# A change to a kernel

A Trainium2 kernel in raw Bass. Each change is traced through the code before it is run; then its result is given, and at the end why.

## The inputs

The reference program's inputs, by name, type and shape:

~~~text
x: float32 [8, 256, 128]
cond_64: float32 [8, 64]
mask_BxS_bf1: bool [8, 256]
L0_cond_g_norm: float32 [128]
L0_cond_Wq: float32 [128, 1024]
L0_cond_Wkv: float32 [128, 128]
L0_cond_q_scale: float32 [64]
L0_cond_k_scale: float32 [64]
L0_cond_null_attn_bias: float32 [16]
L0_cond_w0: float32 [1, 128]
L0_cond_b0: float32 [128]
L0_cond_g0: float32 [128]
L0_cond_w1: float32 [128, 128]
L0_cond_b1: float32 [128]
L0_cond_g1: float32 [128]
L0_cond_w2: float32 [128, 16]
L0_cond_b2: float32 [16]
L0_cond_Wout: float32 [1024, 128]
L0_cond_g_out: float32 [128]
L0_ffn_clip_x: float32 [1]
L0_ffn_clip_down: float32 [1]
L0_ffn_w_gate: float32 [352, 128]
L0_ffn_w_up: float32 [352, 128]
L0_ffn_w_down: float32 [128, 352]
~~~

## The kernel

This version passes the check below. Parts that the changes do not touch are left out, as marked.

~~~python
from contextlib import ExitStack
import concourse.bass as bass
from concourse import mybir
F32 = mybir.dt.float32
F32R = mybir.dt.float32r
BF16 = mybir.dt.bfloat16
I8 = mybir.dt.int8
I32 = mybir.dt.int32
U8 = mybir.dt.uint8
U16 = mybir.dt.uint16
ALU = mybir.AluOpType
ACT = mybir.ActivationFunctionType
AX = mybir.AxisListType
P = 128
B, N, C = 8, 256, 128
H, D = 16, 64
HP = H // 2
I = 352
# ... lines 19 to 25 left out
KEYS1 = N + 2
KEYS0 = P + 1
KEYS = KEYS1 + KEYS0 + 1
BW = N + 2
TABW = N + P - 1
L_EXP, L_RECIP, L_NORM, L_TRANS, L_EVAC, L_VAL, L_OUT = 1, 2, 2, 5, 6, 8, 9
Q_FIRST = 4
Q_SQUARE, Q_POWER, Q_NORMALISE, Q_TRANS, Q_SPLIT = 1, 2, 3, 4, 5
FLUSH = 16
class Step:
    def __init__(self, b, parity, h, kind="loop"):
        self.b, self.parity, self.h, self.kind = b, parity, h, kind
        self.live = kind != "flush"
        self.next = (b + 1, 1 - parity) if kind in ("loop", "first") else None
        self.prev = (b - 1, 1 - parity) if kind != "first" else None
    def head(self, lag):
        h = self.h - lag
        if h >= 0:
            return (self.b * H + h, self.parity, h) if self.live else None
        return ((self.b - 1) * H + h + H, 1 - self.parity, h + H) if self.kind != "first" else None
    def quarter(self, lag):
        h = self.h - lag - Q_FIRST
        if h % 4 or not (self.next if h >= 0 else self.kind in ("loop", "last")):
            return None
        n, parity = self.next if h >= 0 else (self.b, self.parity)
        q = h % H // 4
        return 4 * n + q, q, parity
    def pair(self, lag):
        h = self.h - lag
        return self.b * HP + h // 2 if h >= 0 else (self.b - 1) * HP + (h + H) // 2
# ... lines 56 to 58 left out
def over_batches(eng, step):
    for h in range(H):
        step(Step(0, 0, h, "first"))
    with eng.Fori(0, (B - 2) // 2) as i:
        for h in range(H):
            step(Step(2 * i + 1, 1, h))
        for h in range(H):
            step(Step(2 * i + 2, 0, h))
    for h in range(H):
        step(Step(B - 1, 1, h, "last"))
    for h in range(FLUSH):
        step(Step(B, 0, h, "flush"))
def build(nc, x, cond, mask, g_norm, Wq, Wkv, q_scale, k_scale, null_bias, w0, b0, g0, w1, b1, g1, w2, b2,
          Wout, g_out, clip_x, clip_down, w_gate, w_up, w_down, out):
    table_dram = nc.dram_tensor("relative_table", [H, TABW], F32, kind="Internal")
    with ExitStack() as ctx:
# ... lines 75 to 78 left out
        prob = sb("prob", [P, 2, H, KEYS])
        early = prob[:, 1, :, :].rearrange("p h k -> p (h k)")
        wq = early[:, 0:H * D]
        hid, hidn = (early[:, at:at + 2 * C].rearrange("p (t c) -> p t c", t=2) for at in (H * D, H * D + 2 * C))
        late = prob[:, 0, :, :].rearrange("p h k -> p (h k)")
        wrow = late[:, 0:3 * IT * P].rearrange("p (k t c) -> p k t c", k=3, t=IT)
        ident = sb("ident", [P, P])
        identb = sb("identb", [P, P], BF16)
        neghalf = sb("neghalf", [P, 16])
        X = sb("X", [P, 2 * B, C])
        gcol = sb("gcol", [P, 1])
        wqh = sb("wqh", [P, H * D], F32R)
        wql = sb("wql", [P, H * D], F32R)
        wkv = sb("wkv", [P, 2 * D])
        wout = sb("wout", [P, HP, C])
        gout = sb("gout", [P, 1])
# ... lines 95 to 99 left out
        vnull = sb("vnull", [P, HP, H])
        unull = sb("unull", [H, C])
        nb = sb("nb", [P, H])
        mask_u = sb("mask_u", [1, B * N], U8)
        mask_min = sb("mask_min", [1, 1], I32)
        mrow = sb("mrow", [P, B, KEYS], BF16)
        ones_row = sb("ones_row", [P, P], BF16)
        bias = sb("bias", [P, H, BW])
        w0b, b0b, g0b, b1b, g1b = (sb(n, [P, C]) for n in ("w0b", "b0b", "g0b", "b1b", "g1b"))
        w1s = sb("w1s", [P, C])
        w2s = sb("w2s", [P, H])
        b2c = sb("b2c", [H, 1])
        pos_i = sb("pos_i", [P, 2], I32)
        pos = sb("pos", [P, 2])
        hidT = sb("hidT", [P, N])
        table = sb("table", [H, TABW])
# ... lines 116 to 130 left out
        xn = sb("xn", [P, 2, C])
        xTh = [sb(f"xTh{i}", [P, N], F32R) for i in range(2)]
        xTl = [sb(f"xTl{i}", [P, N], F32R) for i in range(2)]
        xTr = sb("xTr", [P, N])
        kv = sb("kv", [P, 2, 2 * D])
# ... lines 136 to 139 left out
        kz = sb("kz", [P, 2, P])
        kT = [sb(f"kT{i}", [P, KEYS1]) for i in range(2)]
# ... lines 142 to 145 left out
        qT = [sb(f"qT{i}", [P, HP, N]) for i in range(2)]
        score = sb("score", [P, 4, KEYS])
        negmax = sb("negmax", [P, 2, H, 2])
        rowsum = sb("rowsum", [P, 2, H, 2])
        rrow = sb("rrow", [P, 2, H, 2])
        pT = sb("pT", [P, 4, 3 * P])
        oT = sb("oT", [P, 2, HP, N])
        pnT = sb("pnT", [H, N])
        ost = sb("ost", [P, 2, 6])
        omv = sb("omv", [P, 2, 2])
        ors = sb("ors", [P, 2])
        yn = sb("yn", [P, 2, C])
        yT = sb("yT", [P, B * N])
        ymax = sb("ymax", [P, B])
# ... lines 160 to 163 left out
        spare_o = oT[:, :, :, :].rearrange("p a k n -> p (a k n)")
        words = B * N // 4
# ... lines 166 to 173 left out
        spare = prob[:, :, :, :].rearrange("p a h k -> p (a h k)")
        hT = spare[:, 0:IT * B * N].rearrange("p (f n) -> p f n", f=IT)
        res = spare[:, IT * B * N:(IT + 1) * B * N].rearrange("p (t c) -> p t c", c=C)
        hmax = sb("hmax", [P, 4 * IT])
        last_gate, last_up = (spare[:, IT * B * N + 1024 * a:IT * B * N + 1024 * (a + 1)]
                              .rearrange("p (a n) -> p a n", a=2) for a in range(2))
        sds = sb("sds", [P, C])
# ... lines 181 to 190 stand in the diff
        ld_x0, ld_x, ld_proj, ld_mlp0, ld_mlp, ld_rows, ld_misc, ld_wout, ld_ffn = (sem(n) for n in (
            "ld_x0", "ld_x", "ld_proj", "ld_mlp0", "ld_mlp", "ld_rows", "ld_misc", "ld_wout", "ld_ffn"))
        table_out, stored = sem("table_out"), sem("stored")
        ld_bias = [sem(f"ld_bias{k}") for k in range(4)]
        consts = sem("consts")
# ... lines 196 to 204 left out
        xT_done, xT_ready, xT_low, kv_done, kv_ready = (sem(n) for n in (
            "xT_done", "xT_ready", "xT_low", "kv_done", "kv_ready"))
        w_pad, unull_done, unull_ready, vnull_ready, sig_exp = (sem(n) for n in (
            "w_pad", "unull_done", "unull_ready", "vnull_ready", "sig_exp"))
        wq_high, wq_low, ld_w1 = sem("wq_high"), sem("wq_low"), sem("ld_w1")
        k_n2, k_clamp, k_rk, kz_ready, kT_done, kT_ready = (sem(n) for n in (
            "k_n2", "k_clamp", "k_rk", "kz_ready", "kT_done", "kT_ready"))
        q_done, q_sq, q_n2, q_clamp, q_rq, q_norm, qT_done, qT_ready = (sem(n) for n in (
            "q_done", "q_sq", "q_n2", "q_clamp", "q_rq", "q_norm", "qT_done", "qT_ready"))
        s_done, scored, exped, inverted, normed = (sem(n) for n in (
            "s_done", "scored", "exped", "inverted", "normed"))
        pT_done, pT_ready, o_done, oT_ready = (sem(n) for n in ("pT_done", "pT_ready", "o_done", "oT_ready"))
        n_done, n_ready, y_done, y_stat, y_aggr, y_eps, y_rstd, y_norm, yT_done, yT_ready, y_max = (sem(n) for n in (
            "n_done", "n_ready", "y_done", "y_stat", "y_aggr", "y_eps", "y_rstd", "y_norm", "yT_done", "yT_ready",
# ... lines 219 to 234 left out
        def _(sp):
# ... lines 236 to 240 left out
            for dst, src in ((gcol[:, :], col(g_norm)), (wkv[:, :], Wkv), (wq[:, :], Wq),
# ... lines 242 to 247 left out
            for k in range(4):
                for blk in range(2):
                    toeplitz = bass.AP(table_dram, 4 * k * TABW + blk * P, [[1, P], [TABW, 4], [1, P]])
                    sp.dma_start(bias[:, 4 * k:4 * k + 4, blk * (P + 1) + 1:(blk + 1) * (P + 1)], toeplitz)\
                      .then_inc(ld_bias[k], 16)
            for dst, src in ((vcol[0:D, :], col(cond[1])), (vcol[D:P, :], col(cond[1])), (gout[:, :], col(g_out)),
# ... lines 254 to 270 left out
        def _(pool):
            pool.memset(ident[:, :], 0.0).then_inc(consts, 1)
# ... lines 273 to 275 left out
            pool.affine_select(out=ident[:, :], in_=ident[:, :], compare_op=ALU.not_equal, fill=1.0, base=0,
# ... lines 277 to 282 left out
            def power(src, dst, n, width, before, clamped, done, eps):
                before()
                if eps:
                    pool.tensor_scalar(src, src, EPS, 1.0, ALU.add, ALU.mult).then_inc(clamped, 1)
# ... lines 287 to 299 left out
            def y_power(m):
                power(omv[:, :, 1], ors[:, :], m, 2, lambda: held(pool, y_aggr, 2 * (m + 1), pool_passed),
# ... lines 302 to 310 left out
            mlp_power(1)
            pool.dma_start(wout[:, :, :], Wout.rearrange("(k p) c -> p k c", p=P)).then_inc(ld_wout, 16)
            k_power(0)
            pool.wait_ge(ld_rows, 16 * 2)
            pool.tensor_copy(bias[:, :, 0:1], nb[:, :].unsqueeze(2)).then_inc(null_column, 1)
# ... lines 316 to 322 stand in the diff
                    q_power(c, q)
                if head := s.head(L_NORM):
                    g, par, h = head
                    held(pool, inverted, g + 1, pool_passed)
                    for t, cols in ((1, slice(0, KEYS1)), (0, slice(KEYS1, KEYS1 + KEYS0))):
                        pool.tensor_scalar(prob[:, par, h, cols], prob[:, par, h, cols], rrow[:, par, h, t:t + 1],
                                           1.0, ALU.mult, ALU.mult).then_inc(normed, 1)
                if s.kind == "last" and s.h == 10:
                    pool.wait_ge(n_done, s.b)
                    pool.memset(wrow[:, 0:2, IT - 1, :], 0.0).then_inc(w_pad, 1)
                    pool.memset(wrow[:, 2, IT - 1, IL:P], 0.0).then_inc(w_pad, 1)
                if s.next and s.h == 0:
                    x_power(s.next[0])
                if s.prev and s.h == 12:
                    y_power(s.prev[0])
            over_batches(pool, step)
            def over_partitions(k):
                pool.wait_ge(f_v, 1 + 4 * k)
                pool.partition_all_reduce(gmax[:, k:k + 1], amax[:, k:k + 1], P,
                                          bass.bass_isa.ReduceOp.absmax).then_inc(f_p, 1)
            over_partitions(0)
            for k in range(4):
                pool.wait_ge(last_ready, 2 * (k + 1))
                pool.tensor_tensor(hT[:, IT - 1, 512 * k:512 * k + 512], last_gate[:, k % 2, :], last_up[:, k % 2, :],
                                   ALU.mult).then_inc(last_done, 1)
            over_partitions(1)
            for k in range(3):
                pool.wait_ge(scaled, k + 1)
                pool.tensor_tensor(res[:, 4 * k:4 * k + 4, :], res[:, 4 * k:4 * k + 4, :], X[:, 4 * k:4 * k + 4, :],
                                   ALU.add).then_inc(res_ready, 1)
        @block.scalar
        def _(act):
# ... lines 355 to 376 stand in the diff
                act.activation(sq[:, :, :], ps[:, :].rearrange("p (h d) -> p h d", d=D), ACT.Square).then_inc(q_sq, 1)
            def mlp_silu(layer, meanwhile):
                act.wait_ge(mlp_v, 5 + 4 * layer)
                act.activation(hid[:, :, :], hidn[:, :, :], ACT.Silu).then_inc(mlp_a, 1)
                meanwhile()
                act.wait_ge(mlp_t, 2 * layer + 1)
                act.copy(hidT[:, :], bank[0][:, 0:N]).then_inc(mlp_a, 1)
            act.wait_ge(consts, 2)
            act.activation(table_load[:, 0:1], neghalf[:, 0:1], ACT.Silu)
# ... lines 386 to 400 stand in the diff
            def ffn_weights(h):
                if h in (11, 12, 13):
                    k = h - 11
                    act.wait_ge(w_t, k + 1)
                    act.copy(wT[:, k, :, :], score_ps[k % 2][:, 0:IT * P].rearrange("p (t c) -> p t c", t=IT))\
                       .then_inc(w_a, 1)
                if h == 14:
                    act.wait_ge(w_t, 4)
                    act.copy(sdrow[:, :], score_ps[1][:, 0:C]).then_inc(w_a, 1)
            def step(s):
                if head := s.head(L_EVAC):
                    g, par, h = head
                    act.wait_ge(pT_done, g + 1)
                    pair = s.pair(L_EVAC)
                    if not isinstance(pair, int) or pair > 1:
                        act.wait_ge(o_done, pair - 1)
                    act.copy(pT[:, h % 4, :], trans_ps[h % 2][:, 0:3 * P]).then_inc(pT_ready, 1)
# ... lines 418 to 434 stand in the diff
                        act.wait_ge(ld_misc, 16 * 5)
# ... lines 436 to 445 stand in the diff
                        act.wait_ge(scored, 2 * g + (1 if t else 2))
                        act.activation(prob[:, par, h, cols], score[:, h % 4, cols], ACT.Exp, scale=-1.0,
                                       bias=negmax[:, par, h, t:t + 1],
                                       accum_out=rowsum[:, par, h, t:t + 1]).then_inc(exped, 1)
            over_batches(act, step)
            act.activation(table_load[:, 2:3], neghalf[:, 0:1], ACT.Silu)
            for k in range(4):
                for f in range(IT):
# ... lines 454 to 462 left out
                    else:
                        if k > 1:
                            act.wait_ge(last_done, k - 1)
                        if k < 2:
                            cols = slice(512 * (k + 2), 512 * (k + 2) + 512)
                            act.wait_ge(x8, k + 3)
                            act.copy(xqb[:, cols], xq[:, cols]).then_inc(xq_ready, 1)
                        act.activation(last_gate[:, k % 2, :], gate_ps[f][:, :], ACT.Silu,
                                       scale=sgu[:, 0, f:f + 1]).then_inc(last_ready, 1)
                        act.activation(last_up[:, k % 2, :], up_ps[f][:, :], ACT.Copy,
                                       scale=sgu[:, 1, f:f + 1]).then_inc(last_ready, 1)
            for k in range(4):
                for f in range(IT):
                    act.wait_ge(h8, k * IT + f + 1)
# ... lines 477 to 497 stand in the diff
                    pe.wait_ge(q_norm, c)
                for xx, ww in ((xTh, wqh), (xTh, wql), (xTl, wqh)):
                    last = pe.matmul(ps[:, :], xx[par][:, P * (q % 2):P * (q % 2) + P],
                                     ww[:, 512 * (q // 2):512 * (q // 2) + 512], start=xx is xTh and ww is wqh,
                                     stop=xx is xTl)
                last.then_inc(q_done, 1)
            def qT_make(c):
                pe.wait_ge(q_norm, c + 1)
                if not isinstance(c, int) or c > 0:
                    pe.wait_ge(qT_ready, c)
                for k in range(4):
                    head_pair = qn[:, 2 * k:2 * k + 2, :].rearrange("p a d -> p (a d)")
                    last = pe.transpose(qT_ps[:, k * P:k * P + P], head_pair, ident[:, :])
                last.then_inc(qT_done, 1)
            def mlp_turn(layer):
                pe.wait_ge(mlp_a, 2 * layer + 1)
                for t in range(2):
                    last = pe.transpose(bank[0][:, t * P:t * P + P], hid[:, t, :], ident[:, :])
                last.then_inc(mlp_t, 1)
                pe.wait_ge(mlp_a, 2 * layer + 2)
            pe.wait_ge(consts, 3)
            pe.wait_ge(ld_w1, 16)
            mlp_turn(0)
# ... lines 521 to 529 stand in the diff
            pe.wait_ge(kv_ready, 1)
            pe.wait_ge(null_v, 2)
            pe.transpose(misc[:, 0:P], kz[:, 0, :], ident[:, :]).then_inc(null_t, 1)
            mlp_turn(1)
            pe.wait_ge(ld_mlp, 16 * 4)
# ... lines 535 to 541 stand in the diff
            pe.wait_ge(mask_ready, 1)
            least = pe.value_load(mask_min[:, :])
            qT_make(1)
            pe.wait_ge(mlp_v, 11)
            def ffn_weights(h):
                if h in (10, 11, 12):
                    k = h - 10
                    pe.wait_ge(w_v, 3 + k)
                    pe.wait_ge(scored, 2 * B * H)
                    if k > 1:
                        pe.wait_ge(w_a, k - 1)
                    for t in range(IT):
                        last = pe.matmul(score_ps[k % 2][:, t * P:t * P + P], wintb[:, k, t, :], identb[:, :],
                                         start=True, stop=True)
                    last.then_inc(w_t, 1)
                if h == 13:
                    pe.wait_ge(w_a, 2)
# ... lines 559 to 570 stand in the diff
                    k = s.h // 2
                    if s.h == 0:
                        pe.wait_ge(kT_ready, s.b + 1)
                        pe.wait_ge(qT_ready, 4 * s.b + 2)
                    if s.h == HP:
                        pe.wait_ge(qT_ready, 4 * s.b + 4)
                    if not isinstance(g, int) or g > 1:
                        pe.wait_ge(scored, 2 * g)
                    if masked:
                        for a in range(2):
                            pe.matmul(score_ps[a][:, 0:KEYS1 + KEYS0], ones_row[:, :], mrow[:, s.b, 0:KEYS1 + KEYS0],
                                      start=True, stop=True)
                    for t, at, c0 in ((1, 0, 0), (0, KEYS1, P + 1)):
                        for a in range(2):
                            rows = slice(a * D, a * D + D)
                            product = pe.matmul(score_ps[a][:, at:at + KEYS1 - c0],
                                                qT[s.parity][rows, k, t * P:t * P + P], kT[s.parity][rows, c0:KEYS1],
# ... lines 588 to 603 stand in the diff
                    if not isinstance(g, int) or g > 1:
                        pe.wait_ge(pT_ready, g - 1)
# ... lines 606 to 611 stand in the diff
                    if h == 1:
                        pe.wait_ge(v_ready, (s.b if s.h >= L_VAL else s.b - 1) + 1)
                    pair = s.pair(L_VAL)
                    if not isinstance(pair, int) or pair > 0:
                        pe.wait_ge(oT_ready, pair)
                    for blk, c0, c1, i0 in ((1, 0, N, 0), (0, N, N + P, P)):
                        for a in range(2):
                            last = pe.matmul(val_ps[a * D:a * D + D, i0:N], val[par][:, blk, :],
# ... lines 620 to 681 stand in the diff
            with pe.Else():
                over_batches(pe, lambda s: step(s, False))
            pe.wait_ge(w_a, 4)
            for k in range(4):
                pe.wait_ge(xq_ready, k + 1)
                for f in range(IT):
# ... lines 688 to 690 left out
                    elif k:
# ... lines 692 to 714 left out
        def _(dve):
            def x_stats(n):
                for t in range(2):
                    dve.bn_stats(stat[:, t, :], X[:, 2 * n + t, :]).then_inc(x_stat, 1)
# ... lines 719 to 721 left out
            def x_normalise(n):
                dve.wait_ge(x_rstd, n + 1)
                dve.wait_ge(x_aggr, 2 * (n + 1))
                for t in range(2):
                    dve.tensor_scalar(xn[:, t, :], X[:, 2 * n + t, :], mv[:, t, 0:1], rstd[:, t:t + 1],
                                      ALU.subtract, ALU.mult).then_inc(x_norm, 1)
            def xT_split_low(n, par):
                dve.wait_ge(xT_ready, 2 * (n + 1))
                dve.tensor_tensor(xTl[par][:, :], xTr[:, ::-1], xTh[par][:, :].bitcast(F32),
                                  ALU.subtract).then_inc(xT_low, 1)
            def k_norm2(n):
                dve.wait_ge(kv_ready, n + 1)
                for t in range(2):
                    dve.tensor_tensor_reduce(ksq[:, t, :], kv[:, t, 0:D], kv[:, t, 0:D], 1.0, 0.0,
                                             ALU.mult, ALU.add, kn2[:, t:t + 1]).then_inc(k_n2, 1)
            def k_scale_out(src, t):
                dst = kz[:, t, :].rearrange("p (a r) -> p a r", r=D)
                return dve.scalar_tensor_tensor(dst, src.unsqueeze(1).broadcast_to([P, 2, D]), rk[:, t:t + 1],
                                                qks[:, :].unsqueeze(1).broadcast_to([P, 2, D]), ALU.mult, ALU.mult)
            def k_normalise(n):
                dve.wait_ge(k_rk, n + 1)
                for t in range(2):
                    last = k_scale_out(kv[:, t, 0:D], t)
# ... lines 745 to 748 left out
            def q_normalise(c, q, ps):
                dve.wait_ge(q_rq, c + 1)
                if not isinstance(c, int) or c > 0:
                    dve.wait_ge(qT_done, c)
                dve.tensor_tensor(qn[:, :, :], ps[:, :].rearrange("p (h d) -> p h d", d=D),
                                  rq[:, q, :].unsqueeze(2).broadcast_to([P, 8, D]), ALU.mult).then_inc(q_norm, 1)
            def qT_evac(c, q, par):
                dve.wait_ge(qT_done, c + 1)
                dve.tensor_copy(qT[par][:, 4 * (q // 2):4 * (q // 2) + 4, P * (q % 2):P * (q % 2) + P],
                                qT_ps[:, :].rearrange("p (k i) -> p k i", k=4)).then_inc(qT_ready, 1)
            def mlp_norm(k, g, meanwhile):
                layer = k // 4
                dve.wait_ge(mlp_v, k)
                for t in range(2):
                    last = dve.bn_stats(mst[:, t, :], hid[:, t, :])
# ... lines 764 to 770 left out
                for t in range(2):
                    last = dve.tensor_scalar(hidn[:, t, :], hid[:, t, :], mmv[:, t, 0:1], mrs[:, t:t + 1],
                                             ALU.subtract, ALU.mult)
                last.then_inc(mlp_v, 1)
                dve.wait_ge(mlp_v, k + 2)
                dve.tensor_tensor(hidn[:, :, :], hidn[:, :, :], g[:, :].unsqueeze(1).broadcast_to([P, 2, C]),
                                  ALU.mult).then_inc(mlp_v, 1)
# ... lines 778 to 781 left out
            for t in range(2):
                last = dve.scalar_tensor_tensor(hid[:, t, :], w0b[:, :], pos[:, t:t + 1], b0b[:, :], ALU.mult, ALU.add)
# ... lines 784 to 791 left out
            dve.tensor_scalar(wkv[:, :], wkv[:, :], gcol[:, 0:1], None, ALU.mult).then_inc(proj_ready, 1)
            dve.tensor_tensor_reduce(ksq[:, 0, :], condk[:, :], condk[:, :], 1.0, 0.0, ALU.mult, ALU.add,
                                     kn2[:, 0:1]).then_inc(null_v, 1)
            dve.tensor_scalar(wq[:, :], wq[:, :], gcol[:, 0:1], None, ALU.mult).then_inc(proj_ready, 1)
# ... lines 796 to 798 left out
            dve.tensor_tensor(hid[:, :, :], bank[1][:, 0:N].rearrange("p (t c) -> p t c", t=2),
# ... lines 800 to 805 left out
            dve.scalar_tensor_tensor(qks[:, :], qs[:, :], SCALE, ks[:, :], ALU.mult, ALU.mult).then_inc(proj_ready, 1)
            dve.wait_ge(consts, 8)
            dve.tensor_copy(identb[:, :], ident[:, :]).then_inc(mlp_v, 1)
# ... lines 809 to 813 left out
            mask_v = mask_u[:, :].rearrange("p (b n) -> p b n", b=B)
            dve.tensor_scalar(mrow[0:1, :, KEYS1 + 1:KEYS1 + P + 1], mask_v[:, :, ::-1][:, :, P:N], 1.0, -NEG,
                              ALU.subtract, ALU.mult).then_inc(mask_ready, 1)
            dve.wait_ge(mlp_t, 4)
            dve.tensor_scalar(table[:, P - 1:TABW], bank[1][0:H, 0:N], b2c[:, 0:1], None, ALU.add).then_inc(mlp_v, 1)
# ... lines 819 to 823 left out
            dve.sem_inc(yT_ready, 1)
# ... lines 825 to 829 left out
            keys1 = mrow[0:1, :, 0:KEYS1].rearrange("p b (t k) -> p b t k", t=2)[:, :, :, 1:P + 1]
            dve.tensor_scalar(keys1, mask_v[:, :, ::-1].rearrange("p b (t k) -> p b t k", t=2), 1.0, -NEG,
                              ALU.subtract, ALU.mult).then_inc(mask_ready, 1)
            def ffn_weights(h):
                if h == 0:
                    dve.wait_ge(ld_ffn, 16 * 5)
                    dve.tensor_reduce(wmax[:, 0:2, :], wrow[:, 0:2, :, :], AX.X, ALU.max,
                                      apply_absolute_value=True).then_inc(w_v, 1)
                if h == 1:
                    dve.tensor_reduce(wmax[:, 2, 0:1], wrow[:, 2, :, :].rearrange("p t c -> p (t c)"), AX.X, ALU.max,
                                      apply_absolute_value=True).then_inc(w_v, 1)
                    dve.wait_ge(w_v, 2)
                    dve.tensor_copy(wmax[:, 2, 1:IT], wmax[:, 2, 0:1].broadcast_to([P, IT - 1])).then_inc(ffn_w, 1)
                    dve.wait_ge(ffn_w, 1)
                    dve.tensor_scalar(wsc[:, :, :], wmax[:, :, :], 1.0 / QMAX, 1e-30, ALU.mult,
                                      ALU.max).then_inc(ffn_w, 1)
                    dve.wait_ge(ffn_w, 2)
                    dve.reciprocal(winv[:, :, :], wsc[:, :, :]).then_inc(ffn_w, 1)
                if h in (2, 3, 4):
                    k = h - 2
                    dve.wait_ge(ffn_w, 3)
                    dve.tensor_tensor(wint[:, k, :, :], wrow[:, k, :, :],
                                      winv[:, k, :].unsqueeze(2).broadcast_to([P, IT, P]), ALU.mult).then_inc(ffn_w, 1)
                    dve.wait_ge(ffn_w, 4 + k)
                    dve.tensor_copy(wintb[:, k, :, :], wint[:, k, :, :]).then_inc(w_v, 1)
                if h == 4:
                    dve.tensor_copy(wrow[:, 2, 0, :], wsc[:, 2, 0:1].broadcast_to([P, P])).then_inc(w_v, 1)
            def null_values():
                dve.wait_ge(ld_misc, 16 * 5)
                dve.wait_ge(consts, 8)
                for a in range(2):
                    dst = vnull[a * D:a * D + D, :, :].rearrange("p k h -> p (k h)")[:, a::H + 2]
                    dve.tensor_copy(dst, vcol[a * D:a * D + D, 0:1].broadcast_to([D, HP])).then_inc(vnull_ready, 1)
            dve.wait_ge(null_column, 1)
            def step(s):
                if s.h % 2 == 0 and (head := s.head(L_OUT)):
                    g, par, h = head
                    pair = s.pair(L_OUT)
                    dve.wait_ge(o_done, pair + 1)
                    dve.tensor_copy(oT[:, par, h // 2, :], val_ps[:, 0:N]).then_inc(oT_ready, 1)
                if s.live:
                    g = s.b * H + s.h
                    if s.kind == "first" and s.h % 4 == 0:
                        dve.wait_ge(ld_bias[s.h // 4], 16 * 2)
                    held(dve, s_done, g + 1, dve_passed)
                    ps, par, slot = score_ps[s.h % 2], s.parity, s.h % 4
                    for t, c0, w in ((1, 0, KEYS1), (0, KEYS1, KEYS0)):
                        dve.tensor_tensor_reduce(score[:, slot, c0:c0 + w], ps[:, c0:c0 + w], bias[:, s.h, 0:w],
                                                 -1.0, -3.0 * NEG, ALU.add, ALU.min,
                                                 negmax[:, par, s.h, t:t + 1]).then_inc(scored, 1)
                if head := s.head(L_RECIP):
                    g, par, h = head
                    dve.wait_ge(exped, 2 * g + 2)
                    dve.reciprocal(rrow[:, par, h, :], rowsum[:, par, h, :]).then_inc(inverted, 1)
                if s.next:
                    n, _ = s.next
                    if s.h == 0:
                        if s.kind == "first":
                            dve.wait_ge(ld_x, 16)
                        x_stats(n)
                    if s.h == 1:
# ... lines 891 to 915 stand in the diff
                    q_norm2(c, q)
                if quarter := s.quarter(Q_NORMALISE):
                    c, q, _ = quarter
                    q_normalise(c, q, q_ps)
                if quarter := s.quarter(Q_SPLIT):
                    qT_evac(*quarter)
                if s.kind == "first":
# ... lines 923 to 928 left out
                        null_values()
                if (s.kind == "last" and s.h == 14) or (s.kind == "flush" and s.h in (1, 3, 5, 7)):
                    ffn_weights(0 if s.live else (s.h + 1) // 2)
                if s.prev:
# ... lines 933 to 939 stand in the diff
                                          apply_absolute_value=True).then_inc(y_max, 1)
            over_batches(dve, step)
            def scales(k):
                dve.wait_ge(f_p, k + 1)
                dve.scalar_tensor_tensor(asc[:, k:k + 1], sig[:, k:k + 1], 1.0 / QMAX, gmax[:, k:k + 1], ALU.mult,
                                         ALU.mult).then_inc(f_v, 1)
# ... lines 946 to 959 left out
            dve.wait_ge(y_max, B)
            dve.tensor_reduce(amax[:, 0:1], ymax[:, :], AX.X, ALU.max).then_inc(f_v, 1)
            scales(0)
            for k in range(4):
                cols = slice(512 * k, 512 * k + 512)
                dve.tensor_scalar(xq[:, cols], yT[:, cols], ainv[:, 0:1], None, ALU.mult).then_inc(x8, 1)
                if k == 0:
                    dve.tensor_scalar(sgu[:, :, :], wsc[:, 0:2, :], asc[:, 0:1], None, ALU.mult).then_inc(f_v, 1)
# ... lines 968 to 971 left out
            for k in range(4):
                for f in range(IT - 1):
                    n = k * (IT - 1) + f
                    dve.wait_ge(gate_ready, n + 1)
                    dve.scalar_tensor_tensor(hT[:, f, 512 * k:512 * k + 512], up_ps[f][:, :], sgu[:, 1, f:f + 1],
                                             gate[:, n % 2, :], ALU.mult, ALU.mult).then_inc(h_ready, 1)
# ... lines 978 to 986 left out
            def h_quantise(k):
                for f in range(IT):
                    cols = slice(512 * k, 512 * k + 512)
                    dve.tensor_scalar(hq[:, f, cols], hT[:, f, cols], ainv[:, 1:2], None, ALU.mult).then_inc(h8, 1)
            def down_scale(k):
                dve.wait_ge(down_done, k + 1)
                dve.tensor_tensor(res[:, 4 * k:4 * k + 4, :], down_ps[k % 2][:, :].rearrange("p (j c) -> p j c", j=4),
                                  sds[:, :].unsqueeze(1).broadcast_to([P, 4, C]), ALU.mult).then_inc(scaled, 1)
            h_quantise(0)
            dve.tensor_scalar(sds[:, :], sdrow[:, :], asc[:, 1:2], None, ALU.mult).then_inc(f_v, 1)
# ... lines 997 to 1003 left out
            for j in range(4):
                dve.wait_ge(down_done, 3 + j + 1)
                dve.tensor_tensor(res[:, 12 + j, :], last_down_ps[j][:, 0:P], sds[:, :], ALU.mult).then_inc(scaled, 1)
# ... lines 1007 to 1012 left out
_OUTS = [((B, N, C), 'float32')]
def kernel(**inputs):
# ... lines 1015 to 1020 left out
    for name in _INS:
        a = _np.ascontiguousarray(inputs[name])
        arrays[f"in_{name}_dram"] = a
        args.append(nc.dram_tensor(f"in_{name}_dram", a.shape, _mybir.dt.from_np(a.dtype), kind="ExternalInput").ap())
    for i, (shape, dtype) in enumerate(_OUTS):
        dt = _mybir.dt.from_np(_np.dtype(dtype))
        args.append(nc.dram_tensor(f"out_{i}_dram", shape, dt, kind="ExternalOutput").ap())
# ... lines 1028 to 1031 left out
~~~

## The check

Each version is built for the chip and then run in the instruction-level simulator with its race detector on. The run must end, and the outputs must be finite and agree with the reference within bounds. A version can fail by a data race, a semaphore race, a deadlock, NaN or inf, wrong values, a read of memory that it has not written, or a refusal by the build. The simulator fills memory that was never written with NaN and refuses most reads of bytes that still belong to an earlier tile.

## Change 1, to the kernel above

~~~diff
--- before.py
+++ after.py
@@ -181,10 +181,9 @@
         bank = [ctx.enter_context(nc.psum_tensor(f"bank{i}", [P, 512], F32)) for i in range(8)]
         score_ps, trans_ps = bank[0:2], bank[2:4]
         val_ps, q_ps, qT_ps, misc = bank[4], bank[5], bank[6], bank[7]
-        def y_out(s, t):
-            return q_ps[:, 0:P] if t and s.kind == "flush" else misc[:, t * P:t * P + P]
-        def null_out(s):
-            return qT_ps[0:H, 0:N] if s.kind == "flush" else misc[0:H, N:2 * N]
+        def y_out(t):
+            return misc[:, t * P:t * P + P]
+        null_out = qT_ps[0:H, N:2 * N]
         gate_ps, up_ps, down_ps = bank[0:3], bank[3:6], bank[6:8]
         last_down_ps = bank[2:6]
         q_ps0 = [bank[i] for i in (5, 2, 3, 4)]
@@ -316,7 +315,7 @@
             for q in range(4):
                 q_power(q, q)
             def step(s):
-                if s.next and s.h == 5:
+                if s.next and s.h == 8:
                     k_power(s.next[0])
                 if quarter := s.quarter(Q_POWER):
                     c, q, _ = quarter
@@ -355,22 +354,22 @@
             for dst, src in ((w0b[:, :], row(w0[0])), (b0b[:, :], row(b0)), (g0b[:, :], row(g0))):
                 act.dma_start(dst, src).then_inc(ld_mlp0, 16)
             act.dma_start(w1s[:, :], w1).then_inc(ld_w1, 16)
-            def xT_evac(n, par):
+            def xT_evac(n, par, ps):
                 act.wait_ge(xT_done, n + 1)
-                act.copy(xTh[par][:, :], misc[:, 0:N]).then_inc(xT_ready, 1)
-                act.copy(xTr[:, :], misc[:, 0:N][:, ::-1]).then_inc(xT_ready, 1)
-            def kv_evac(n):
+                act.copy(xTh[par][:, :], ps[:, 0:N]).then_inc(xT_ready, 1)
+                act.copy(xTr[:, :], ps[:, 0:N][:, ::-1]).then_inc(xT_ready, 1)
+            def kv_evac(n, ps):
                 act.wait_ge(kv_done, n + 1)
-                act.copy(kv[:, :, :], misc[:, N:2 * N].rearrange("p (t c) -> p t c", t=2)).then_inc(kv_ready, 1)
+                act.copy(kv[:, :, :], ps[:, 0:N].rearrange("p (t c) -> p t c", t=2)).then_inc(kv_ready, 1)
             def v_copy(n, par):
                 if not isinstance(n, int) or n > 1:
                     act.wait_ge(o_done, HP * (n - 1))
                 act.wait_ge(kv_ready, n + 1)
                 act.copy(val[par][:, :, :], kv[:, :, D:2 * D]).then_inc(v_ready, 1)
-            def kT_evac(n, par):
+            def kT_evac(n, par, ps):
                 act.wait_ge(kT_done, n + 1)
                 act.copy(kT[par][:, :].rearrange("p (b k) -> p b k", b=2)[:, :, 1:P + 1],
-                         misc[:, 0:N].rearrange("p (b k) -> p b k", b=2)).then_inc(kT_ready, 1)
+                         ps[:, 0:N].rearrange("p (b k) -> p b k", b=2)).then_inc(kT_ready, 1)
             def q_square(c, ps):
                 act.wait_ge(q_done, c + 1)
                 act.wait_ge(q_n2, c) if not isinstance(c, int) or c > 0 else None
@@ -386,15 +385,15 @@
             mlp_silu(0, lambda: None)
             act.wait_ge(proj_ready, 2)
             act.copy(wqh[:, :], wq[:, :]).then_inc(wq_high, 1)
-            xT_evac(0, 0)
-            kv_evac(0)
+            xT_evac(0, 0, misc)
+            kv_evac(0, bank[6])
             mlp_silu(1, lambda: q_square(0, q_ps0[0]))
             act.activation(table_load[:, 1:2], neghalf[:, 0:1], ACT.Exp)
             act.wait_ge(null_t, 1)
             for par in range(2):
                 act.copy(kT[par][:, 0:KEYS1:P + 1], misc[:, 0:2]).then_inc(null_a, 1)
             q_square(1, q_ps0[1])
-            kT_evac(0, 0)
+            kT_evac(0, 0, misc)
             v_copy(0, 0)
             for q in range(2):
                 q_square(q + 2, q_ps0[q + 2])
@@ -418,17 +417,17 @@
                 if s.next:
                     n, par = s.next
                     if s.h == 3:
-                        xT_evac(n, par)
-                    if s.h == 4:
-                        kv_evac(n)
-                    if s.h == 8:
-                        kT_evac(n, par)
+                        xT_evac(n, par, qT_ps)
+                    if s.h == 7:
+                        kv_evac(n, qT_ps)
+                    if s.h == 11:
+                        kT_evac(n, par, qT_ps)
                     if s.h == 10:
                         v_copy(n, par)
                 if quarter := s.quarter(Q_SQUARE):
                     q_square(quarter[0], q_ps)
                 if s.kind == "first":
-                    if s.h == 14:
+                    if s.h == 11:
                         act.wait_ge(unull_done, 1)
                         act.copy(unull[:, :], misc[0:H, 0:C]).then_inc(unull_ready, 1)
                     if s.h == 15:
@@ -436,10 +435,10 @@
                         act.activation(sig[:, :], clips[:, :], ACT.Exp, scale=-1.0).then_inc(sig_exp, 1)
                 if s.kind == "flush":
                     ffn_weights(s.h)
-                if s.prev and s.h == 10:
+                if s.prev and s.h == 7:
                     m, _ = s.prev
                     act.wait_ge(n_done, m + 1)
-                    act.copy(pnT[:, :], null_out(s)).then_inc(n_ready, 1)
+                    act.copy(pnT[:, :], null_out).then_inc(n_ready, 1)
                 if head := s.head(L_EXP):
                     g, par, h = head
                     for t, cols in ((1, slice(0, KEYS1)), (0, slice(KEYS1, KEYS1 + KEYS0))):
@@ -477,21 +476,21 @@
                     act.copy(hqb[:, f, 512 * k:512 * k + 512], hq[:, f, 512 * k:512 * k + 512]).then_inc(hq_ready, 1)
         @block.tensor
         def _(pe):
-            def xT_make(n):
+            def xT_make(n, ps):
                 pe.wait_ge(x_norm, 2 * (n + 1))
                 for t in range(2):
-                    last = pe.transpose(misc[:, t * P:t * P + P], xn[:, t, :], ident[:, :])
+                    last = pe.transpose(ps[:, t * P:t * P + P], xn[:, t, :], ident[:, :])
                 last.then_inc(xT_done, 1)
-            def kv_make(n):
+            def kv_make(n, ps):
                 pe.wait_ge(xT_ready, 2 * (n + 1))
                 for t in range(2):
-                    last = pe.matmul(misc[:, N + t * P:N + t * P + P], xTr[:, t * P:t * P + P], wkv[:, :],
+                    last = pe.matmul(ps[:, t * P:t * P + P], xTr[:, t * P:t * P + P], wkv[:, :],
                                      start=True, stop=True)
                 last.then_inc(kv_done, 1)
-            def kT_make(n):
+            def kT_make(n, ps):
                 pe.wait_ge(kz_ready, n + 1)
                 for t in range(2):
-                    last = pe.transpose(misc[:, t * P:t * P + P], kz[:, t, :], ident[:, :])
+                    last = pe.transpose(ps[:, t * P:t * P + P], kz[:, t, :], ident[:, :])
                 last.then_inc(kT_done, 1)
             def q_make(c, q, par, ps):
                 if not isinstance(c, int) or c >= 4:
@@ -521,9 +520,9 @@
             for t in range(2):
                 last = pe.matmul(bank[1][:, t * P:t * P + P], hidT[:, t * P:t * P + P], w1s[:, :], start=True, stop=True)
             last.then_inc(mlp_t, 1)
-            xT_make(0)
+            xT_make(0, misc)
             pe.wait_ge(proj_ready, 1)
-            kv_make(0)
+            kv_make(0, bank[6])
             pe.wait_ge(wq_low, 1)
             pe.wait_ge(xT_low, 1)
             q_make(0, 0, 0, q_ps0[0])
@@ -535,7 +534,7 @@
             pe.matmul(bank[1][0:H, 0:N], w2s[:, :], hidT[:, :], start=True, stop=True).then_inc(mlp_t, 1)
             q_make(1, 1, 0, q_ps0[1])
             pe.wait_ge(null_a, 2)
-            kT_make(0)
+            kT_make(0, misc)
             q_make(2, 2, 0, q_ps0[2])
             qT_make(0)
             q_make(3, 3, 0, q_ps0[3])
@@ -559,12 +558,22 @@
                     pe.wait_ge(w_v, 6)
                     pe.matmul(score_ps[1][:, 0:C], wrow[:, 2, 0, :], ident[:, :], start=True, stop=True).then_inc(w_t, 1)
             def null_output():
-                pe.wait_ge(kT_ready, 2)
+                pe.wait_ge(kT_ready, 1)
                 pe.wait_ge(vnull_ready, 2)
                 pe.wait_ge(ld_wout, 16)
                 for k in range(HP):
                     last = pe.matmul(misc[0:H, 0:C], vnull[:, k, :], wout[:, k, :], start=k == 0, stop=k == HP - 1)
                 last.then_inc(unull_done, 1)
+            def null_weights(s):
+                par = s.prev[1]
+                for t, at in ((0, KEYS1), (1, 0)):
+                    last = pe.transpose(null_out[:, t * P:t * P + P], prob[:, par, :, at], ident[:, :])
+                last.then_inc(n_done, 1)
+            def y_products(m, par, k):
+                pe.wait_ge(oT_ready, HP * m + k + 1)
+                for t in range(2):
+                    pe.matmul(y_out(t), oT[:, par, k, t * P:t * P + P], wout[:, k, :], start=k + t == 0, stop=False,
+                              skip_group_check=True)
             def step(s, masked):
                 if s.live and s.h % 2 == 0:
                     g = s.b * H + s.h
@@ -588,16 +597,6 @@
                                                 start=not masked, stop=True, skip_group_check=True)
                             if t == 0:
                                 product.then_inc(s_done, 1)
-                if s.next and s.h == 3:
-                    n, _ = s.next
-                    if not isinstance(n, int):
-                        pe.wait_ge(yT_ready, n - 1)
-                    xT_make(n)
-                if s.prev and s.h == 15:
-                    pe.wait_ge(y_norm, 2 * (s.prev[0] + 1))
-                    for t in range(2):
-                        last = pe.transpose(misc[:, t * P:t * P + P], yn[:, t, :], ident[:, :])
-                    last.then_inc(yT_done, 1)
                 if head := s.head(L_TRANS):
                     g, par, h = head
                     pe.wait_ge(normed, 2 * g + 2)
@@ -606,6 +605,72 @@
                     for k, c0 in enumerate((KEYS1 + 1, P + 2, 1)):
                         last = pe.transpose(trans_ps[h % 2][:, k * P:k * P + P], prob[:, par, h, c0:c0 + P], ident[:, :])
                     last.then_inc(pT_done, 1)
+                if s.kind == "first":
+                    if s.h == 0:
+                        qT_make(2)
+                    if s.h == 4:
+                        pe.wait_ge(xT_ready, 4)
+                        qT_make(3)
+                    if s.h == 10:
+                        null_output()
+                if s.kind == "flush":
+                    ffn_weights(s.h)
+                if quarter := s.quarter(0):
+                    if quarter[1] == 0:
+                        pe.wait_ge(xT_low, s.next[0] + 1)
+                    q_make(*quarter, q_ps)
+                if quarter := s.quarter(Q_TRANS):
+                    if s.h == 0:
+                        pe.wait_ge(yT_ready, s.b)
+                    if s.next and s.h == 4:
+                        pe.wait_ge(xT_ready, 2 * (s.next[0] + 1))
+                    if s.h == 8:
+                        pe.wait_ge(kv_ready, s.next[0] + 1)
+                        if s.prev:
+                            pe.wait_ge(n_ready, s.prev[0] + 1)
+                    if s.h == 12:
+                        pe.wait_ge(kT_ready, s.next[0] + 1)
+                    qT_make(quarter[0])
+                if s.next:
+                    n, par = s.next
+                    if s.h == 2:
+                        pe.wait_ge(qT_ready, 4 * s.b + 3)
+                        xT_make(n, qT_ps)
+                    if s.h == 6:
+                        pe.wait_ge(qT_ready, 4 * s.b + 4)
+                        if s.prev:
+                            null_weights(s)
+                        kv_make(n, qT_ps)
+                    if s.h == 10:
+                        pe.wait_ge(qT_ready, 4 * s.b + 5)
+                        kT_make(n, qT_ps)
+                if s.prev:
+                    m, par = s.prev
+                    if s.h == 6 and not s.next:
+                        if s.kind == "last":
+                            pe.wait_ge(qT_ready, 4 * B)
+                        else:
+                            pe.wait_ge(yT_ready, m + 1)
+                        null_weights(s)
+                    if s.h % 2 == 0 and s.h <= 10:
+                        y_products(m, par, s.h // 2 + 2)
+                    if s.h == 10:
+                        pe.wait_ge(n_ready, m + 1)
+                        for t in range(2):
+                            pe.matmul(y_out(t), pnT[:, t * P:t * P + P], unull[:, :], start=False, stop=True,
+                                      skip_group_check=True).then_inc(y_done, 1)
+                    if s.h == 14:
+                        if s.next:
+                            pe.wait_ge(qT_ready, 4 * s.b + 6)
+                        pe.wait_ge(y_norm, 2 * (m + 1))
+                        for t in range(2):
+                            last = pe.transpose(qT_ps[:, t * P:t * P + P], yn[:, t, :], ident[:, :])
+                        last.then_inc(yT_done, 1)
+                if s.live and s.h == 14:
+                    if s.kind == "first":
+                        pe.wait_ge(unull_ready, 1)
+                    y_products(s.b, s.parity, 0)
+                    y_products(s.b, s.parity, 1)
                 if s.h % 2 and (head := s.head(L_VAL)):
                     g, par, h = head
                     pe.wait_ge(pT_ready, g + 1)
@@ -620,62 +685,6 @@
                                              pT[:, (h - 1 + a) % 4, c0:c1], start=blk == 1, stop=blk == 0,
                                              skip_group_check=True)
                     last.then_inc(o_done, 1)
-                if s.kind == "first":
-                    if s.h in (1, 3):
-                        qT_make(2 + s.h // 2)
-                    if s.h == 12:
-                        null_output()
-                    if s.h == 15:
-                        pe.wait_ge(unull_ready, 1)
-                if s.kind == "flush":
-                    ffn_weights(s.h)
-                if s.next:
-                    n, par = s.next
-                    if s.h == 3:
-                        kv_make(n)
-                    if s.h == 7:
-                        kT_make(n)
-                if quarter := s.quarter(0):
-                    if quarter[1] == 0:
-                        pe.wait_ge(xT_low, s.next[0] + 1)
-                    q_make(*quarter, q_ps)
-                if quarter := s.quarter(Q_TRANS):
-                    qT_make(quarter[0])
-                if s.prev:
-                    m, par = s.prev
-                    def y_products(t, pairs):
-                        for k in pairs:
-                            pe.matmul(y_out(s, t), oT[:, par, k, t * P:t * P + P], wout[:, k, :],
-                                      start=k == 0, stop=False, skip_group_check=True)
-                    def y_null(t):
-                        pe.matmul(y_out(s, t), pnT[:, t * P:t * P + P], unull[:, :], start=False, stop=True,
-                                  skip_group_check=True).then_inc(y_done, 1)
-                    if s.h == 9:
-                        if s.next:
-                            pe.wait_ge(kT_ready, s.b + 2)
-                        elif s.live:
-                            pe.wait_ge(yT_ready, m + 1)
-                        for t, at in ((0, KEYS1), (1, 0)):
-                            last = pe.transpose(null_out(s)[:, t * P:t * P + P], prob[:, par, :, at], ident[:, :])
-                        last.then_inc(n_done, 1)
-                    if s.live and s.h in (10, 11):
-                        t = s.h - 10
-                        if t == 0:
-                            pe.wait_ge(n_ready, m + 1)
-                            pe.wait_ge(oT_ready, HP * (m + 1))
-                        y_products(t, range(HP))
-                        y_null(t)
-                    if not s.live and s.h in (1, 2, 3, 5, 7, 9):
-                        if s.h == 1:
-                            pe.wait_ge(yT_ready, m + 1)
-                        pairs = {1: (0, 1), 2: (2, 3)}.get(s.h, ((s.h + 5) // 2,))
-                        pe.wait_ge(oT_ready, HP * m + pairs[-1] + 1)
-                        for t in range(2):
-                            y_products(t, pairs)
-                    if not s.live and s.h == 10:
-                        pe.wait_ge(n_ready, m + 1)
-                        y_null(0)
-                        y_null(1)
             with pe.If(least != ALL_KEYS):
                 pe.wait_ge(mask_ready, 4)
                 over_batches(pe, lambda s: step(s, True))
@@ -891,25 +900,25 @@
                         x_normalise(n)
                     if s.h == 3:
                         xT_split_low(n, 1 - s.parity)
-                    if s.h == 6:
+                    if s.h == 9:
                         k_normalise(n)
                 if s.prev:
                     m, _ = s.prev
                     if s.h == 12:
                         dve.wait_ge(y_done, 2 * (m + 1))
                         for t in range(2):
-                            dve.bn_stats(ost[:, t, :], y_out(s, t)).then_inc(y_stat, 1)
+                            dve.bn_stats(ost[:, t, :], y_out(t)).then_inc(y_stat, 1)
                         held(dve, y_stat, 2 * (m + 1), dve_passed)
                         for t in range(2):
                             dve.bn_aggr(omv[:, t, :], ost[:, t, :]).then_inc(y_aggr, 1)
                     if s.h == 13:
                         dve.wait_ge(y_rstd, m + 1)
                         for t in range(2):
-                            dve.tensor_scalar(yn[:, t, :], y_out(s, t), omv[:, t, 0:1], ors[:, t:t + 1],
+                            dve.tensor_scalar(yn[:, t, :], y_out(t), omv[:, t, 0:1], ors[:, t:t + 1],
                                               ALU.subtract, ALU.mult).then_inc(y_norm, 1)
                 if s.next:
                     n, par = s.next
-                    if s.h == 4:
+                    if s.h == 7:
                         k_norm2(n)
                 if quarter := s.quarter(Q_SQUARE):
                     c, q, _ = quarter
@@ -933,7 +942,7 @@
                     m, _ = s.prev
                     if s.h == 15:
                         dve.wait_ge(yT_done, m + 1)
-                        dve.tensor_scalar(yT[:, bass.ds(m * N, N)], misc[:, 0:N], gout[:, 0:1], None, ALU.mult)\
+                        dve.tensor_scalar(yT[:, bass.ds(m * N, N)], qT_ps[:, 0:N], gout[:, 0:1], None, ALU.mult)\
                            .then_inc(yT_ready, 1)
                         dve.wait_ge(yT_ready, m + 2)
                         dve.tensor_reduce(ymax[:, bass.ds(m, 1)], yT[:, bass.ds(m * N, N)], AX.X, ALU.max,
~~~

### Trace

1. The hunks, in order.
   - `y_out(t)` is always bank 7 (`misc`), columns 0:256. `null_out` is always bank 6 (`qT_ps`), rows 0:16, columns 256:512.
   - Pool: `k_power` moves from h 5 to 8.
   - ACT: `xT_evac`, `kv_evac` and `kT_evac` take a bank. Prologue: misc, bank 6, misc. Loop: bank 6 at h 3, 7, 11. The `unull` copy moves 14 to 11, `pnT` 10 to 7.
   - PE: the makers take a bank; `null_output` waits `kT_ready` 1; `null_weights` and `y_products` are new; the body of `step` is reordered.
   - DVE: `k_normalise` 6 to 9, `k_norm2` 4 to 7, yT is read from bank 6.

2. Prologue. `xT_make(0, misc)` writes bank 7, and `kv_make(0, bank[6])` waits `xT_ready` 2, so both ACT reads of bank 7 are over. `pe.wait_ge(kv_ready, 1)` stands before the null transpose and before `qT_make(0)`, the next writer of bank 6. `kT_make(0, misc)` follows `null_a` 2. The q banks are 5, 2, 3, 4, so none is bank 6. Closed.

3. Turns of bank 6 in a loop batch b (n=b+1, m=b-1). `quarter(4)` gives c=4b+2 at h 0 (offset -8), 4b+3 at h 4, 4n at h 8, 4n+1 at h 12. `quarter(5)` evacuates these at h 1, 5, 9, 13, leaving `qT_ready` at 4b+3, 4b+4, 4b+5, 4b+6. PE waits exactly these at h 2, 6, 10, 14 before xT, null+kv, kT and yT. With b=3: 15, 16, 17, 18.

4. The other direction, ACT or DVE reading while PE writes the next occupant. At h 4 `xT_ready` 2(n+1) covers both copies. At h 8 `kv_ready` n+1 and `n_ready` m+1 cover both ACT reads; `null_weights` is issued before `kv_make`, so ACT's `kv_done` wait also means the null transposes have landed, since the Trainium skill's TensorE page says matmuls complete in program order. At h 12 it is `kT_ready` n+1. At h 0 `yT_ready` must be at least b: one initial `sem_inc` plus m'=0..b-2 gives b. With b=1 the value 1 is the initial one; with b=7 it is 7. Every handover carries a wait.

5. The ends. Last (b=7): h 0 and 4 make quarters 30 and 31; at h 6 `qT_ready` 4B=32 holds after the h 5 copy. No quarter exists at h 8 or 12. The h 14 yT transpose has no `qT_ready` wait, but `n_ready` 7 was waited at h 10 of the same PE stream. Flush: `yT_ready` m+1=8, reached after m=6 (6+2). h 14 again follows `n_ready` 8. Closed.

6. First batch. PE makes qT 2 at h 0 and qT 3 at h 4 after `xT_ready` 4. Does h 4 close a loop? The scores at h 4 wait `scored` 8, which needs DVE's score at step 3; that stands at the head of the step. DVE then waits `xT_ready` 4 in `xT_split_low`, which comes from ACT step 3 and PE h 2, which waits `qT_ready` 3 and `x_norm` 4 (DVE step 1). The DVE steps that normalise quarters 2 and 3 and copy their transposes in this batch are not printed; a copy of quarter 2 by step 2 and of quarter 3 at one of steps 3 to 6 fits. The printed lines hold no cycle.

7. `null_output` at h 10 needs `vnull_ready` 2. PE has by then issued scores for heads 10 and 11, so DVE can reach step 11. The step that holds `null_values()` is left out, so this stays open but shows no fault. The bank side: `kT_ready` 1 is ACT's last read of bank 7 in the prologue. ACT copies `unull` at h 11, and PE waits `unull_ready` before `y_products(0, 0, 0)` at h 14.

8. Accumulation in bank 7. `start=k + t == 0` is true only for k=0, t=0. Does t=1 at k=0 add to stale data? The Trainium skill's PSUM page says `first_mm` clears the bits of the whole 2 KiB bank in the quadrants written. The output is 128 partitions, so all four are cleared, and the t=1 matmul overwrites columns 128:256. No other start occurs in bank 7 before `stop=True` at h 10: xT, kv, kT and null have moved away. Pairs: 0,1 at h 14; then `s.h // 2 + 2` gives 2,3,4,5,6,7 at h 0..10. All eight, once each.

9. Are the pairs ready? DVE copies pair k at step 2k+10: pair 0 at 10, pair 1 at 12, pair 2 at 14, pair 7 at 24, that is h 8. Each product waits `oT_ready` 8m+k+1 and is issued at or after h 14 for pairs 0 and 1, and h 10 for pair 7. `L_VAL` now comes last in a step, but works only at odd h, where PE otherwise has only transposes (and FFN work in flush). No inversion. oT's slot is rewritten two batches later, behind a later `o_done` from PE. Closed.

10. Restart of bank 7 against its reader. DVE runs `bn_stats` at h 12 after `y_done` 2(m+1), then the `yn` writes at h 13. PE at h 14 waits `y_norm` 2(m+1) before the transpose, and only after that issues `y_products(s.b, s.parity, 0)`. This holds in the last batch too. The wait needs DVE step 13 and Pool step 12, whose inputs are PE h 10 and h 12: no cycle.

11. `null_weights` at h 6 reads all heads of `prob[:, par]`. Head 15 of m was waited by PE at h 4 through `normed` 2g+2 (lag 5). The same parity is next written by ACT in batch b+1, after ACT's own `n_done` wait at h 7. In last, the Pool `w_pad` wait `n_done` s.b=7 equals m+1 for m=6. `pnT` is overwritten only after an `n_done` that follows PE's earlier reads. Closed.

12. The k chain. kv at PE h 6, ACT 7, `k_norm2` DVE 7, Pool 8, `k_normalise` DVE 9, `kT_make` PE 10, ACT 11. Scores of batch n wait `kT_ready` n+1. DVE 7 runs `k_norm2` before `q_normalise`, and PE h 6 waits nothing from that normalise; DVE 9 runs `k_normalise` before the qT copy, both needed only at PE h 10. kv's reuse: DVE's last read leads through `kz_ready` and `kT_done` to ACT. xTr is read by PE at h 6 and rewritten after the next `xT_done`. `v_copy` at ACT 10 waits `kv_ready`.

13. At h 4, `q_make(4n)` precedes `qT_make(4b+3)`: it waits `q_norm` 4n and `xT_low` n+1, both DVE step 3, fed by ACT 3 and PE 2. At h 8, `q_norm` 4n+1 comes from DVE 7. In first at h 4, `qT_make(3)` precedes `q_make(4)`. No cycle.

14. After the batches, `down_ps` takes banks 6 and 7. The final yT read from bank 6 precedes DVE's xq, ACT's `xq_ready` and PE; bank 7 is covered by `y_norm`. Operands keep their shapes, and all callers of the changed signatures were updated.

15. Weighing. The riskiest new access is the reopening of bank 7 at h 14, closed by `pe.wait_ge(y_norm, 2 * (m + 1))`; next is yT in bank 6, closed by `pe.wait_ge(yT_ready, s.b)`. What remains is the unseen first-batch DVE placement of `null_values()` and of the two quarter copies, which could only deadlock. The forecast is a pass.

Verdict before the run: it passes the check (chance of passing: 85 in 100).

### Result

The version passed the check. It also gave the right result on a Trainium2 chip.

## Why change 1 passed

A near version failed with a data race:

~~~text
PsumBankConflict: PSUM bank conflict (core 0): Activation READ(bank6) and the earlier PE WRITE(bank6) both use PSUM bank 6, partitions 0-31, and nothing orders them: the earlier instruction is PE instruction #233 and engine Activation is only synchronized with PE instructions through #231.
Prior Instruction I-3523 :  PE Matmult out=[dt.float32@bank6_set+384:[[512, 16], [1, 128]]] in=[dt.float32@ident_set:[[128, 128], [1, 128]], dt.float32@prob_set:[[12416, 128], [388, 16]]] start_tensor_calc=True stop_tensor_calc=True is_transpose=True tile_size=(128, 32) tile_position=(0, 0)  update:S[n_done]++1
[cut]
~~~

From that version to this one:

~~~diff
--- before.py
+++ after.py
@@ -565,4 +565,9 @@
                     last = pe.matmul(misc[0:H, 0:C], vnull[:, k, :], wout[:, k, :], start=k == 0, stop=k == HP - 1)
                 last.then_inc(unull_done, 1)
+            def null_weights(s):
+                par = s.prev[1]
+                for t, at in ((0, KEYS1), (1, 0)):
+                    last = pe.transpose(null_out[:, t * P:t * P + P], prob[:, par, :, at], ident[:, :])
+                last.then_inc(n_done, 1)
             def y_products(m, par, k):
                 pe.wait_ge(oT_ready, HP * m + k + 1)
@@ -634,4 +639,6 @@
                     if s.h == 6:
                         pe.wait_ge(qT_ready, 4 * s.b + 4)
+                        if s.prev:
+                            null_weights(s)
                         kv_make(n, qT_ps)
                     if s.h == 10:
@@ -640,12 +647,10 @@
                 if s.prev:
                     m, par = s.prev
-                    if s.h == 6:
+                    if s.h == 6 and not s.next:
                         if s.kind == "last":
                             pe.wait_ge(qT_ready, 4 * B)
-                        if s.kind == "flush":
+                        else:
                             pe.wait_ge(yT_ready, m + 1)
-                        for t, at in ((0, KEYS1), (1, 0)):
-                            last = pe.transpose(null_out[:, t * P:t * P + P], prob[:, par, :, at], ident[:, :])
-                        last.then_inc(n_done, 1)
+                        null_weights(s)
                     if s.h % 2 == 0 and s.h <= 10:
                         y_products(m, par, s.h // 2 + 2)
~~~

The weakest place is bank 6 at h 6, where PE writes two results in one turn: the null-weight transposes in columns 256:512 and the kv product in 0:256. ACT reads both at h 7, and `kv_evac` comes first, waiting only on `kv_done`.

The passing version calls `null_weights(s)` before `kv_make(n, qT_ps)`. Matmuls complete in program order (the Trainium skill's TensorE page). So `kv_done` also says that both transposes have landed, and ACT's read meets no open write in the bank. Later, `kv_ready` and `n_ready` hold the next PE writer back at h 8.

The near version issued `kv_make` first and the transposes afterwards in the `s.prev` block. `kv_done` then said nothing about them. The message names the later of the two writes, `bank6_set+384` with `update:S[n_done]++1`, as #233, and says ACT was synchronised only through #231. #231 is likely the second kv matmul, and the ACT read, whose instruction is cut, is likely `kv_evac`; the `pnT` copy would have waited for `n_done`.

Disjoint columns do not help. The rule, in the message and on the Trainium skill's PSUM page, is that two engines may not use one bank and 32-partition quadrant unordered.

The trace in hindsight. Step 4 decided it: it states that `null_weights` is issued before `kv_make`, so that `kv_done` covers the null transposes, which is exactly what the near version lacked. Step 15 nevertheless ranked the reopening of bank 7 and the yT transpose as the riskiest accesses and left this pair out. Steps 6 and 7 rested on left-out DVE lines: the first-batch copies of quarters 2 and 3, and the step that holds `null_values()`. The pass settles that neither deadlocks in the simulator. The right result on the chip shows that the run ends there as well. The recounts of `qT_ready` (15, 16, 17, 18 for b=3), of `yT_ready` 8 in flush and of the eight pairs agree with the code.

To carry over. When two PE results are put in one PSUM bank and read by another engine under separate semaphores, check that the first wait the reader meets belongs to the last PE write of that turn. Disjoint columns of the bank give no protection.
